# Token numbers for the output scatter taken from the sorted table instead of a row tag; index copies moved to the Scalar engine; expert-phase Vector step reordered

A Trainium2 kernel in raw Bass, reviewed for correctness before it was run.

## The reference

~~~python
import numpy as np
import jax
import jax.numpy as jnp
def _softmax(x, axis=-1):
    return jax.nn.softmax(x, axis=axis)
def _gelu(x):
    return jax.nn.gelu(x, approximate=True)
def _silu(x):
    return jax.nn.silu(x)
def _sigmoid(x):
    return jax.nn.sigmoid(x)
def _layernorm(x, axis=-1, eps=1e-05):
    m = jnp.mean(x, axis=axis, keepdims=True)
    v = jnp.var(x, axis=axis, keepdims=True)
    return (x - m) / jnp.sqrt(v + eps)
def _scatter_add(tgt, idx, src, axis=0):
    return tgt.at[idx].add(src)
def _segment_sum(src, seg, n):
    return jax.ops.segment_sum(src, seg, n)
kernel_name = 'mk_seq_postln_d1_jaxref_r8_9c6664'
def setup_inputs(seed: int=0):
    np.random.seed(seed)
    _w = jnp.asarray
    def _L0_attn_setup():
        import jax, jax.numpy as jnp
        import numpy as np
        DIM = 128
        key = jax.random.key(seed)
        kx, kw = jax.random.split(key)
        x = jax.random.normal(kx, (4, 256, DIM), dtype=jnp.float32)
        W_qkv = jax.random.normal(kw, (3 * DIM, DIM), dtype=jnp.float32) * DIM ** (-0.5)
        return {'x': x, 'W_qkv': W_qkv}
    _L0_attn_in = _L0_attn_setup()
    def _L0_ffn_setup():
        import jax, jax.numpy as jnp
        import numpy as np
        E, K, D, H = (8, 2, 128, 256)
        B, S = (1, 128)
        def _grouped_swiglu(x_sorted, counts, w1, w2, w3):
            if hasattr(jax.lax, 'ragged_dot'):
                gs = counts.astype(jnp.int32)
                h = jax.nn.silu(jax.lax.ragged_dot(x_sorted, w1, gs)) * jax.lax.ragged_dot(x_sorted, w3, gs)
                return jax.lax.ragged_dot(h, w2, gs)
            pos = jnp.arange(x_sorted.shape[0])
            eid = jnp.searchsorted(jnp.cumsum(counts), pos, side='right')
            out = jnp.zeros((x_sorted.shape[0], w2.shape[-1]), x_sorted.dtype)
            for e in range(w1.shape[0]):
                xm = jnp.where((eid == e)[:, None], x_sorted, 0.0)
                he = jax.nn.silu(xm @ w1[e]) * (xm @ w3[e])
                out = out + he @ w2[e]
            return out
        key = jax.random.key(seed)
        k0, k1, k2, k3, k4 = jax.random.split(key, 5)
        sD = 1.0 / np.sqrt(D)
        sH = 1.0 / np.sqrt(H)
        return {'hidden_states': jax.random.normal(k0, (B, S, D), jnp.float32), 'gate_w': jax.random.normal(k1, (E, D), jnp.float32) * sD, 'w1': jax.random.normal(k2, (E, D, H), jnp.float32) * sD, 'w2': jax.random.normal(k3, (E, H, D), jnp.float32) * sH, 'w3': jax.random.normal(k4, (E, D, H), jnp.float32) * sD}
    _L0_ffn_in = _L0_ffn_setup()
    _d = {'L0_attn_x': _L0_attn_in['x'], 'L0_attn_W_qkv': _L0_attn_in['W_qkv'], 'L0_ffn_gate_w': _L0_ffn_in['gate_w'], 'L0_ffn_w1': _L0_ffn_in['w1'], 'L0_ffn_w2': _L0_ffn_in['w2'], 'L0_ffn_w3': _L0_ffn_in['w3']}
    _x0 = _d['L0_attn_x']
    _d['L0_attn_x'] = jax.random.normal(jax.random.fold_in(jax.random.key(seed), 1), (32, 256, 128), dtype=_x0.dtype)
    del _x0
    return _d
def reference(L0_attn_x, L0_attn_W_qkv, L0_ffn_gate_w, L0_ffn_w1, L0_ffn_w2, L0_ffn_w3):
    def _L0_attn_ref(x, W_qkv):
        import jax, jax.numpy as jnp
        import numpy as np
        DIM = 128
        qkv = jnp.einsum('bnd,ed->bne', x, W_qkv)
        B, N, _ = qkv.shape
        qkv = qkv.reshape(B, N, 3, DIM).transpose(2, 0, 1, 3)
        q, k, v = (qkv[0], qkv[1], qkv[2])
        scale = DIM ** (-0.5)
        attn = jnp.einsum('bnd,bmd->bnm', q * scale, k)
        attn = jax.nn.softmax(attn, axis=-1)
        out = jnp.einsum('bnm,bmd->bnd', attn, v)
        return out
    def _L0_ffn_ref(hidden_states, gate_w, w1, w2, w3):
        import jax, jax.numpy as jnp
        import numpy as np
        E, K, D, H = (8, 2, 128, 256)
        B, S = (1, 128)
        def _grouped_swiglu(x_sorted, counts, w1, w2, w3):
            if hasattr(jax.lax, 'ragged_dot'):
                gs = counts.astype(jnp.int32)
                h = jax.nn.silu(jax.lax.ragged_dot(x_sorted, w1, gs)) * jax.lax.ragged_dot(x_sorted, w3, gs)
                return jax.lax.ragged_dot(h, w2, gs)
            pos = jnp.arange(x_sorted.shape[0])
            eid = jnp.searchsorted(jnp.cumsum(counts), pos, side='right')
            out = jnp.zeros((x_sorted.shape[0], w2.shape[-1]), x_sorted.dtype)
            for e in range(w1.shape[0]):
                xm = jnp.where((eid == e)[:, None], x_sorted, 0.0)
                he = jax.nn.silu(xm @ w1[e]) * (xm @ w3[e])
                out = out + he @ w2[e]
            return out
        x = hidden_states.reshape(-1, D)
        N = x.shape[0]
        scores = jax.nn.softmax(x @ gate_w.T, axis=-1)
        top_scores, sel = jax.lax.top_k(scores, K)
        sel_flat = sel.T.reshape(-1)
        scores_flat = top_scores.T.reshape(-1)
        order = jnp.argsort(sel_flat, stable=True)
        tok_sorted = order % N
        scores_sorted = scores_flat[order]
        counts = jnp.bincount(sel_flat, length=E)
        x_sorted = x[tok_sorted]
        y = _grouped_swiglu(x_sorted, counts, w1, w2, w3)
        weighted = y * scores_sorted[:, None]
        out = jnp.zeros((N, D), x.dtype).at[tok_sorted].add(weighted)
        return out.reshape(hidden_states.shape)
    x = L0_attn_x
    x = _layernorm(x + _L0_attn_ref(x, L0_attn_W_qkv), axis=-1)
    x = _layernorm(x + _L0_ffn_ref(x, L0_ffn_gate_w, L0_ffn_w1, L0_ffn_w2, L0_ffn_w3), axis=-1)
    return x
_drawn_inputs = setup_inputs
def setup_inputs(seed=0):
    import zlib
    import numpy as np
    out = dict(_drawn_inputs(seed))
    spreads = {}
    factors = {}
    for name, (base, spread) in spreads.items():
        noise = np.random.default_rng([zlib.crc32(name.encode()), seed]).standard_normal(out[name].shape)
        drawn = base * np.exp(spread * noise) if base else spread * noise
        out[name] = jnp.asarray(drawn.astype(out[name].dtype))
    for name, factor in factors.items():
        out[name] = (out[name] * factor).astype(out[name].dtype)
    return out
~~~

## The kernel before

This version passed the check below.

Parts that the change does not touch are left out, as marked.

~~~python
from contextlib import ExitStack
import concourse.bass as bass
from concourse import mybir
F32 = mybir.dt.float32
BF16 = mybir.dt.bfloat16
I32 = mybir.dt.int32
U32 = mybir.dt.uint32
ALU = mybir.AluOpType
ACT = mybir.ActivationFunctionType
X = mybir.AxisListType.X
P = 128
EPS = 1e-5
class At:
    def __init__(self, quarter, offset):
        self.quarter, self.offset = quarter, offset
    def __add__(self, n):
        return At(self.quarter, self.offset + n)
    def __sub__(self, n):
        return At(self.quarter, self.offset - n)
    @property
    def number(self):
        return self.quarter * 4 + self.offset
# ... lines 23 to 28 left out
    @property
    def turn(self):
        return self.quarter + self.offset // 4
    def valid(self, count):
        return not isinstance(self.quarter, int) or 0 <= self.number < count
def wait(engine, semaphore, value):
    if not isinstance(value, int) or value > 0:
        engine.wait_ge(semaphore, value)
def steps(engine, first_whole, last_whole, last, step):
    turns = (last_whole + 1 - first_whole) // 4
    for n in range(first_whole):
        step(At(0, n))
    with engine.Fori(0, turns) as turn:
        for n in range(4):
            step(At(turn, first_whole + n))
    for n in range(first_whole + 4 * turns, last + 1):
        step(At(0, n))
def pair_path(experts):
    path, start = [], 1
    for a in range(experts - 1):
        rest = [b for b in range(a + 1, experts) if b != start]
        path += [(a, b) for b in [start] + rest]
        start = path[-1][1] if path[-1][1] > a + 1 else experts - 1
    assert len(set(path)) == experts * (experts - 1) // 2
    assert all(set(p) & set(q) for p, q in zip(path, path[1:]))
    return path
def attention_moe(nc, x, w_qkv, gate_w, w1, w2, w3, out):
    BATCHES, N, D = x.shape
    E, _, H = w1.shape
    C = N // P
    TILES = BATCHES * C
    TOKENS = BATCHES * N
    K = 2
    HC = H // P
    PATH = pair_path(E)
    PAIRS = len(PATH)
    ROW = D + E + 1
    TAG = D + E
    BLOCKS = TOKENS // P
    ITEMS = (K * BLOCKS + PAIRS - 1 + 1) // 2 * 2
    DONE_LAG = PAIRS // 2 + 1
    GROUP = 8
    SCALE = float(D) ** -0.5
    WE = 2 * H
    assert D == P and N == 2 * P and H == 2 * P and BATCHES % 4 == 0 and BLOCKS % 4 == 0 and BLOCKS <= P
    assert K * BLOCKS + PAIRS - 1 <= ITEMS and TILES % GROUP == 0
    assert 2 * DONE_LAG >= K + PAIRS - 1
    x_tiles = x.rearrange("b (c p) d -> b p c d", p=P)
    out_rows = out.rearrange("b n d -> (b n) d")
    rows_dram = nc.dram_tensor("rows", [TOKENS, ROW], F32, kind="Internal").ap()
    row_tiles = rows_dram.rearrange("(b c p) r -> b p c r", p=P, c=C)
    with ExitStack() as ctx:
        def sb(name, shape, dt=F32):
            return ctx.enter_context(nc.sbuf_tensor(name, shape, dt))
        def sem(name):
            return ctx.enter_context(nc.semaphore(name))
        def sems(name, n):
            return [sem(f"{name}{i}") for i in range(n)]
        ident = sb("ident", [P, P])
        before = sb("before", [P, P], BF16)
        ones = sb("ones", [P, P], BF16)
        expert_i = sb("expert_i", [P, E], I32)
        expert_f = sb("expert_f", [P, E])
        one_i = sb("one_i", [P, E], I32)
        bit_i = sb("bit_i", [P, E], I32)
        bit_f = sb("bit_f", [P, E])
        code_i = sb("code_i", [P, PAIRS], I32)
        code_f = sb("code_f", [P, PAIRS])
        has_i = sb("has_i", [P, E, PAIRS], I32)
        has_f = sb("has_f", [P, E, PAIRS])
        item_i = sb("item_i", [P, ITEMS], I32)
        item_f = sb("item_f", [P, ITEMS])
        slot_i = sb("slot_i", [P, BLOCKS], I32)
        slot_f = sb("slot_f", [P, BLOCKS])
        edge_i = sb("edge_i", [P, 1], I32)
        lane_i = sb("lane_i", [P, 1], I32)
        edge_f = sb("edge_f", [P, 2])
        eps_col = sb("eps_col", [P, C])
        minus_half = sb("minus_half", [P, C])
        var = sb("var", [P, C])
        zeros = sb("zeros", [P, PAIRS])
        w_in = sb("w_in", [P, 3, D])
        wqk = sb("wqk", [P, D])
# ... lines 112 to 127 left out
        rstd = sb("rstd", [P, 2, C])
        x1 = sb("x1", [P, 4, C, ROW])
        x1T = sb("x1T", [P, 2, N])
        top = sb("top", [P, 2, C, 8])
# ... lines 132 to 192 left out
        bank = [ctx.enter_context(nc.psum_tensor(f"bank{i}", [P, 512], F32)) for i in range(8)]
# ... lines 194 to 253 left out
        rowhot_ready = sem("rowhot_ready")
        blkhot_ready = sem("blkhot_ready")
        tiles_put = sem("tiles_put")
        lanes_put = sem("lanes_put")
        group_done = sem("group_done")
        scan_ready = sem("scan_ready")
        blocks_before = sem("blocks_before")
        npast_ready = sem("npast_ready")
        cells_ready = sem("cells_ready")
        aimed = sem("aimed")
        items_known = sem("items_known")
        gathered = sems("gathered", 4)
        turned = sem("turned")
        w_placed = sem("w_placed")
        h_ready = sem("h_ready")
        act_ready = sem("act_ready")
        gated_ready = sem("gated_ready")
        y_ready = sem("y_ready")
        summed = sem("summed")
        stats2_ready = sem("stats2_ready")
        mv2_ready = sem("mv2_ready")
        rstd2_ready = sem("rstd2_ready")
        res_ready = sem("res_ready")
        stored = sems("stored", 4)
        POOL_CONSTANTS = 12 + PAIRS
        WHOLE = (6, 29)
        LAST = BATCHES - 1 + 5
        STEPS = ITEMS // 2
        WHOLE2 = (DONE_LAG + 3, BLOCKS - 5)
        assert WHOLE2[0] % 2 == 0
        LAST2 = BLOCKS - 1 + DONE_LAG + 2
        def load_values(engine, registers, table, tops):
            engine.load(registers, table)
            return [nc.s_assert_within(engine.snap(r), 0, top, skip_runtime_bounds_check_because=
                                       "an item's expert is below E, its block at most BLOCKS")
                    for r, top in zip(registers, tops)]
        TOP_EXPERT = (E - 1) * WE
        TOP_BLOCK = BLOCKS * P
        TOP_COLUMN = BLOCKS * ROW
        block = ctx.enter_context(nc.Block())
        @block.sync
        def _(sp):
            sp.dma_start(w_in[:], w_qkv.rearrange("(j e) d -> e j d", e=P)).then_inc(w_loaded, 16)
            sp.dma_start(gate_in[:], gate_w).then_inc(w_loaded, 16)
            def load(b):
                wait(sp, hid_ready, (b - 3).number)
                sp.dma_start(xin[:, b.slot], x_tiles[b.number]).then_inc(x_loaded[b.slot], 16)
            def keep(b):
                sp.wait_ge(scored, (b + 1).number)
                sp.dma_start(row_tiles[b.number], x1[:, b.slot]).then_inc(rows_stored[b.slot], 16)
            def step(i):
                if (i + 2).valid(BATCHES):
                    load(i + 2)
                if (i - 5).valid(BATCHES):
                    keep(i - 5)
                if isinstance(i.quarter, int) and i.number == 2:
                    sp.dma_start(w13[:, :, 0, :], w1.rearrange("e d h -> d e h")).then_inc(e_loaded, 16)
                if isinstance(i.quarter, int) and i.number == 4:
                    sp.dma_start(w13[:, :, 1, :], w3.rearrange("e d h -> d e h")).then_inc(e_loaded, 16)
                if isinstance(i.quarter, int) and i.number == 5:
                    for c in range(HC):
                        sp.dma_start(w2s[:, :, c * D:(c + 1) * D],
                                     w2.rearrange("e (c h) d -> c h e d", h=P)[c]).then_inc(e_loaded, 16)
            load(At(0, 0))
            load(At(0, 1))
            steps(sp, *WHOLE, LAST, step)
        @block.gpsimd
        def _(pool):
            pool.memset(ident[:], 0.0).then_inc(made, 1)
            pool.wait_ge(made, 1)
            pool.affine_select(out=ident[:], in_=ident[:], compare_op=ALU.not_equal, fill=1.0,
                               base=0, pattern=[[-1, P]], channel_multiplier=1).then_inc(made, 1)
            pool.memset(before[:], 1.0).then_inc(made, 1)
            pool.memset(ones[:], 1.0).then_inc(made, 1)
            pool.wait_ge(made, 3)
            pool.affine_select(out=before[:], in_=before[:], compare_op=ALU.is_gt, fill=0.0,
                               base=0, pattern=[[1, P]], channel_multiplier=-1).then_inc(made, 1)
            pool.iota(expert_i[:], [[1, E]], 0, 0).then_inc(made, 1)
            pool.iota(item_i[:], [[1, ITEMS]], 0, 0).then_inc(made, 1)
            pool.iota(slot_i[:], [[P, BLOCKS]], 0, 1).then_inc(made, 1)
            pool.iota(edge_i[:], [[0, 1]], 0, P).then_inc(made, 1)
            pool.iota(lane_i[:], [[0, 1]], 0, 1).then_inc(made, 1)
            pool.memset(eps_col[:], EPS).then_inc(made, 1)
            pool.memset(minus_half[:], -0.5).then_inc(made, 1)
            for q, (a, b) in enumerate(PATH):
                pool.memset(code_i[:, q:q + 1], (1 << a) + (1 << b)).then_inc(made, 1)
            def deviation(b):
                pool.wait_ge(mv_ready, (b + 1).number * C)
                pool.tensor_tensor(var[:, 0:C], mv[:, b.half, :, 1], eps_col[:, 0:C], ALU.add).then_inc(var_ready, 1)
# ... lines 343 to 345 left out
            def score_rows(b):
# ... lines 347 to 349 left out
                pool.wait_ge(chosen_ready, (b + 1).number)
                pool.tensor_tensor(weight[:], chosen[:], expd[:, b.slot], ALU.mult).then_inc(weight_ready, 1)
                pool.wait_ge(weight_ready, (b + 1).number)
                pool.tensor_tensor(x1[:, b.slot, :, D:D + E], weight[:],
                                   rtotal[:, b.slot, :, None].broadcast_to([P, C, E]), ALU.mult)\
                    .then_inc(scored, 1)
            def see(b):
# ... lines 357 to 363 left out
            def keep_pairs(b):
                pool.tensor_tensor(pairhot_all[:, bass.ds(b.number * C, C), :], pairhot[:, b.slot],
                                   pairhot[:, b.slot], ALU.mult).then_inc(pairs_kept, 1)
            def step(i):
                if (i - 2).valid(BATCHES):
# ... lines 369 to 371 left out
                if (i - 5).valid(BATCHES):
                    score_rows(i - 5)
                    keep_pairs(i - 5)
            pool.wait_ge(made, POOL_CONSTANTS)
            pool.wait_ge(made_v, 1)
            steps(pool, *WHOLE, LAST, step)
            for g in range(TILES // GROUP):
                pool.wait_ge(blkhot_ready, g + 1)
                pool.tensor_tensor(blktok[:, g % 2, :, 0, :], blkhot[:, g % 2],
                                   tiles_bf[:, g * GROUP:(g + 1) * GROUP, None].broadcast_to([P, GROUP, BLOCKS]),
                                   ALU.mult).then_inc(tiles_put, 1)
            for s in range(4):
                pool.wait_ge(rows_stored[s], BATCHES // 4 * 16)
            def gather(n):
                pool.wait_ge(aimed, (n + 1).number)
                pool.sem_inc(pool_turns)
                pool.indirect_dma_start(
                    out=row_in[:, n.slot, :], out_offset=None, in_=rows_dram,
                    in_offset=bass.IndirectOffsetOnAxis(ap=aim_at[:, n.slot, :], axis=0))\
                    .then_inc(gathered[n.slot], 16)
            def deviation2(f):
                pool.wait_ge(mv2_ready, (f + 1).number)
                pool.tensor_tensor(var[:, 0:1], mv2[:, f.slot, 1:2], eps_col[:, 0:1], ALU.add).then_inc(var2_ready, 1)
                pool.wait_ge(var2_ready, (f + 1).number)
                pool.tensor_tensor(rstd2[:, f.slot, :], var[:, 0:1], minus_half[:, 0:1], ALU.pow)\
                    .then_inc(rstd2_ready, 1)
            def scatter_out(f):
                pool.wait_ge(res_ready, (f + 1).number)
                pool.sem_inc(pool_turns)
                pool.indirect_dma_start(
                    out=out_rows, in_=res[:, f.slot, :], in_offset=None,
                    out_offset=bass.IndirectOffsetOnAxis(ap=token[:, f.slot, :], axis=0))\
                    .then_inc(stored[f.slot], 16)
            def step2(m):
                if (m + 4).valid(BLOCKS):
                    gather(m + 4)
                if (m - DONE_LAG - 2).valid(BLOCKS):
                    scatter_out(m - DONE_LAG - 2)
                if (m - DONE_LAG).valid(BLOCKS):
                    deviation2(m - DONE_LAG)
            for n in range(4):
                gather(At(0, n))
            steps(pool, *WHOLE2, LAST2, step2)
            for s in range(4):
                pool.wait_ge(stored[s], BLOCKS // 4 * 16)
        @block.scalar
        def _(act):
            act.preload_act_table(ACT.Exp)
            act.wait_ge(prep_ps, 1)
            act.activation(wqk[:], bank[0][:, 0:D], ACT.Copy, scale=SCALE).then_inc(prep_sb, 1)
            act.wait_ge(prep_ps, 2)
            act.activation(wvT[:], bank[1][:, 0:D], ACT.Copy).then_inc(prep_sb, 1)
            act.wait_ge(prep_ps, 3)
            act.activation(gateT[:], bank[2][:, 0:E], ACT.Copy).then_inc(prep_sb, 1)
            act.wait_ge(made_v, 3)
            def keep_xT(b):
                act.wait_ge(xT_ready, (b + 1).number)
                act.activation(xT[:, b.half], xT_ps, ACT.Copy).then_inc(xT_kept, 1)
            def keep_yv(b):
                act.wait_ge(yv_ready, (b + 1).number)
                act.activation(yv[:, b.half].rearrange("p j n -> p (j n)"), yv_ps, ACT.Copy)\
                    .then_inc(yv_kept, 1)
            def exponent(b):
                act.wait_ge(nmax_ready, (b + 1).number)
                for c in range(C):
                    act.activation(prob[:, b.half, c, :], s_ps[:, c, :], ACT.Exp,
                                   bias=nmax[:, b.half, c:c + 1],
                                   accum_out=psum_[:, b.half, c:c + 1]).then_inc(prob_ready, 1)
            def keep_pT(b):
                act.wait_ge(pT_ready, (b + 1).number)
                act.activation(probT[:, b.half], pT_ps, ACT.Copy).then_inc(pT_kept, 1)
            def keep_x1T(b):
                act.wait_ge(x1T_ready, (b + 1).number)
                act.activation(x1T[:, b.half], x1T_ps, ACT.Copy).then_inc(x1T_kept, 1)
                act.activation(x1[:, b.slot, :, TAG], slot_f[:, bass.ds(b.number * C, C)], ACT.Copy)
            def exponent_logits(b):
                act.wait_ge(shifted_ready, (b + 1).number)
                for c in range(C):
                    act.activation(expd[:, b.slot, c, :], shifted[:, b.half, c, :], ACT.Exp,
                                   accum_out=total[:, b.slot, c:c + 1]).then_inc(expd_ready, 1)
            def step(i):
                if (i - 5).valid(BATCHES):
                    exponent_logits(i - 5)
                if (i - 1).valid(BATCHES):
# ... lines 456 to 462 left out
                if (i + 1).valid(BATCHES):
                    keep_xT(i + 1)
            keep_xT(At(0, 0))
            steps(act, *WHOLE, LAST, step)
            act.preload_act_table(ACT.Silu)
            for g in range(TILES // GROUP):
                act.wait_ge(blkhot_ready, g + 1)
                act.activation(blktok[:, g % 2, :, 1, :], blkhot[:, g % 2], ACT.Copy, scale=lane_f[:, 0:1])\
                    .then_inc(lanes_put, 1)
            def keep_block(n):
                act.activation(xT_all[:, bass.ds(n.number, 1), :], blkT_ps[n.half][:, None, 0:P], ACT.Copy)
                act.activation(rows_all[:, bass.ds(n.number, 1), :], row_in[:, n.slot, None, :], ACT.Copy)
            def silu(m, k):
                act.wait_ge(h_ready, (m.number * 2) + (k + 1))
                act.activation(act1[:, k], h_ps[k][:, 0:HC * P], ACT.Silu).then_inc(act_ready, 1)
            def place_w(k, expert):
                act.activation(w_now[:, k], w13_flat[:, bass.ds(expert, WE)], ACT.Copy).then_inc(w_placed, 1)
            experts = [act.alloc_register(f"expert{k}") for k in range(4)]
            expert = []
            def step2(m):
                if m.half == 0 and (m + 1).valid(STEPS):
                    expert[:] = load_values(act, experts, act_tab[0:1, bass.ds((m + 1).number * 2, 4)],
                                            [TOP_EXPERT] * 4)
                for k in range(2):
                    if m.valid(STEPS):
                        silu(m, k)
                    if (m + 1).valid(STEPS):
                        place_w(k, expert[m.half * 2 + k])
                if (m + 2).valid(BLOCKS):
                    keep_block(m + 2)
            for n in range(2):
                act.wait_ge(turned, n + 1)
                keep_block(At(0, n))
            act.wait_ge(e_loaded, 16 * (2 + HC))
            act.wait_ge(items_known, 1)
            expert[:] = load_values(act, experts, act_tab[0:1, 0:4], [TOP_EXPERT] * 4)
            for k in range(2):
                place_w(k, expert[k])
            steps(act, *WHOLE2, LAST2, step2)
        @block.tensor
        def _(pe):
            pe.wait_ge(w_loaded, 32)
            pe.wait_ge(made, 2)
            pe.matmul(bank[0][:, 0:D], w_in[:, 0, :], w_in[:, 1, :], start=True, stop=True).then_inc(prep_ps, 1)
            pe.transpose(bank[1][:, 0:D], w_in[:, 2, :], ident[:]).then_inc(prep_ps, 1)
            pe.transpose(bank[2][:, 0:E], gate_in[:, :], ident[0:E, 0:E]).then_inc(prep_ps, 1)
            pe.wait_ge(prep_sb, 3)
            pe.wait_ge(made, 5)
            pe.wait_ge(made_v, 1)
            def turn_x(b):
                pe.wait_ge(x_loaded[b.slot], 16 * (b.turn + 1))
                for c in range(C):
                    ins = pe.transpose(xT_ps[:, c * P:(c + 1) * P], xin[:, b.slot, c, :], ident[:])
# ... lines 516 to 523 left out
            def weigh(b):
                pe.wait_ge(pT_kept, (b + 1).number)
                wait(pe, hid_ready, b.number)
                for c in range(C):
                    for m in range(C):
# ... lines 529 to 557 left out
            def route(b):
                pe.wait_ge(x1T_kept, (b + 1).number)
                wait(pe, best_ready, b.number)
                for c in range(C):
                    ins = pe.matmul(logit_ps[:, c, :], x1T[:, b.half, c * P:(c + 1) * P], gateT[:],
                                    start=True, stop=True)
                ins.then_inc(logit_ready, 1)
            def step(i):
                if (i - 2).valid(BATCHES):
                    weigh(i - 2)
                if (i - 5).valid(BATCHES):
                    if not (i - 2).valid(BATCHES):
                        pe.wait_ge(hid_ready, BATCHES)
                        wait(pe, picked_ready, (i - 5).number)
                    rank(i - 5)
                if i.valid(BATCHES):
# ... lines 574 to 604 left out
            def turn_block(n):
                pe.wait_ge(gathered[n.slot], 16 * (n.turn + 1))
                pe.transpose(blkT_ps[n.half][:, 0:P], row_in[:, n.slot, 0:D], ident[:]).then_inc(turned, 1)
            def up(m, k, column):
                wait(pe, gated_ready, m.number * 2 + (k - 1))
                pe.wait_ge(w_placed, m.number * 2 + (k + 1))
                for c in range(2 * HC):
# ... lines 612 to 623 left out
            def step2(m):
                if m.half == 0 and m.valid(STEPS + 1):
                    value[:] = load_values(pe, items, pe_tab[:].rearrange("o i j -> o (i j)")[
                        0:1, bass.ds(m.number * 4, 8)], [TOP_EXPERT, TOP_BLOCK] * 4)
                for k in range(2):
                    if m.valid(STEPS):
                        up(m, k, value[4 * m.half + 2 * k + 1])
                    if k == 0 and (m + 2).valid(BLOCKS):
                        turn_block(m + 2)
                    if (m - 1).valid(STEPS):
                        if not m.valid(STEPS):
                            pe.wait_ge(gated_ready, ITEMS - 1 + k)
                        down(m - 1, k, value[4 * m.half + 2 * k])
            turn_block(At(0, 0))
            turn_block(At(0, 1))
            pe.wait_ge(items_known, 2)
            steps(pe, *WHOLE2, LAST2, step2)
        @block.vector
        def _(ve):
            ve.memset(seen[:], 0.0).then_inc(made_v, 1)
            ve.memset(zeros[:], 0.0)
            ve.memset(one_i[:], 1)
            ve.memset(rows_all[:, BLOCKS, :], 0.0)
            ve.memset(xT_all[:, BLOCKS, :], 0.0)
            ve.memset(pe_tab[:], 0)
            ve.memset(act_tab[:], 0)
            ve.memset(ve_tab[:], 0).then_inc(made_v, 1)
            ve.wait_ge(made, POOL_CONSTANTS)
            ve.wait_ge(made_v, 2)
            ve.tensor_copy(slot_f[:], slot_i[:]).then_inc(made_v, 1)
            ve.tensor_copy(item_f[:], item_i[:])
            ve.tensor_copy(tiles_bf[:], item_i[:, 0:TILES])
            ve.tensor_copy(lane_f[:], lane_i[:])
            ve.tensor_copy(expert_f[:], expert_i[:])
            ve.tensor_copy(code_f[:], code_i[:])
            ve.tensor_copy(edge_f[:, 0:1], edge_i[:])
            ve.tensor_scalar(edge_f[:, 1:2], edge_i[:], float(P), None, ALU.add)
            ve.tensor_tensor(bit_i[:], one_i[:], expert_i[:], ALU.logical_shift_left)
            ve.tensor_tensor(has_i[:], code_i[:, None, :].broadcast_to([P, E, PAIRS]),
                             expert_i[:, :, None].broadcast_to([P, E, PAIRS]), ALU.logical_shift_right)\
                .then_inc(made_v, 1)
            ve.wait_ge(made_v, 4)
            ve.tensor_scalar(has_i[:], has_i[:], 1, None, ALU.bitwise_and)
            ve.tensor_copy(bit_f[:], bit_i[:]).then_inc(made_v, 1)
            ve.wait_ge(made_v, 5)
            ve.tensor_copy(has_f[:], has_i[:]).then_inc(made_v, 1)
            ve.wait_ge(made_v, 6)
            def row_max(b):
                ve.wait_ge(s_ready, (b + 1).number)
                ve.tensor_reduce(nmax[:, b.half, :], s_ps, X, ALU.max, negate=True).then_inc(nmax_ready, 1)
            def choose_a(b):
                if isinstance(b.quarter, int) and b.number == 0:
                    ve.wait_ge(logit_ready, 1)
                for c in range(C):
# ... lines 678 to 692 left out
            def choose_d(b):
                ve.wait_ge(onehot_ready, (b + 1).number)
                ve.tensor_tensor(bits[:], onehot[:, b.slot], bit_f[:, None, None, :].broadcast_to([P, C, K, E]),
                                 ALU.mult).then_inc(bits_ready, 1)
            def choose_e(b):
                ve.wait_ge(bits_ready, (b + 1).number)
# ... lines 699 to 705 left out
            def place_a(b):
                ve.wait_ge(rank_ready, (b + 1).number)
                if (b + 1).valid(BATCHES):
                    ve.wait_ge(logit_ready, (b + 2).number)
                ve.tensor_tensor(picked[:], rank_ps, pairhot[:, b.slot], ALU.mult).then_inc(picked_ready, 1)
            def place_b(b):
                ve.wait_ge(picked_ready, (b + 1).number)
# ... lines 713 to 721 left out
            def residual(b):
                ve.wait_ge(rinv_ready, (b + 1).number)
                ve.wait_ge(o_ready, (b + 1).number)
                ve.wait_ge(x_loaded[b.slot], 16 * (b.turn + 1))
                for c in range(C):
                    ins = ve.scalar_tensor_tensor(out=hid[:, b.half, c, :], in0=o_ps[:, c, :],
# ... lines 728 to 730 left out
            def statistics(b):
                ve.wait_ge(hid_ready, (b + 1).number)
                for c in range(C):
                    ve.bn_stats(stats[:, c, :], hid[:, b.half, c, :]).then_inc(stats_ready, 1)
            def aggregate(b):
                for c in range(C):
                    ve.bn_aggr(mv[:, b.half, c, :], stats[:, c, :]).then_inc(mv_ready, 1)
            def normalise(b):
                ve.wait_ge(rstd_ready, (b + 1).number)
                wait(ve, rows_stored[b.slot], b.turn * 16)
                for c in range(C):
                    ins = ve.tensor_scalar(x1[:, b.slot, c, 0:D], hid[:, b.half, c, :],
# ... lines 743 to 786 left out
            tabled(ve.tensor_tensor_scan(upto[:], count[:], zeros[:], 0.0, ALU.add, ALU.add))
            tabled(ve.tensor_tensor(start[:], upto[:], count[:], ALU.subtract))
            ve.wait_ge(pairs_kept, BATCHES)
            ve.wait_ge(ranked, BATCHES)
            tabled(ve.tensor_tensor(started[:], pairhot_all[:], start[:, None, :].broadcast_to([P, TILES, PAIRS]),
                                    ALU.mult))
            tabled(ve.tensor_reduce(pos_f[:], started[:], X, ALU.add))
            tabled(ve.tensor_tensor(pos_i[:], pos_f[:], rank_all[:], ALU.add))
# ... lines 795 to 798 left out
            for g in range(TILES // GROUP):
                wait(ve, group_done, g - 1)
                ve.tensor_tensor(blkhot[:, g % 2], item_f[:, None, 0:BLOCKS].broadcast_to([P, GROUP, BLOCKS]),
                                 posblk[:, g * GROUP:(g + 1) * GROUP, None].broadcast_to([P, GROUP, BLOCKS]),
                                 ALU.is_equal).then_inc(blkhot_ready, 1)
                ve.tensor_tensor(rowhot[:, g % 2], item_f[:, None, 0:P].broadcast_to([P, GROUP, P]),
                                 posrow[:, g * GROUP:(g + 1) * GROUP, None].broadcast_to([P, GROUP, P]),
                                 ALU.is_equal).then_inc(rowhot_ready, 1)
            ve.wait_ge(group_done, TILES // GROUP)
            tabled(ve.tensor_copy(sorted_f[:], bank[2][:, BLOCKS:2 * BLOCKS]))
            tabled(ve.scalar_tensor_tensor(out=sorted_f[:], in0=bank[2][:, 0:BLOCKS], scalar=float(P),
                                           in1=sorted_f[:], op0=ALU.mult, op1=ALU.add))
            def aim(n):
                ve.tensor_scalar(aim_at[:, n.slot, :], sorted_f[:, bass.ds(n.number, 1)], 1.0, None, ALU.mult)\
                    .then_inc(aimed, 1)
            for n in range(4):
                aim(At(0, n))
            tabled(ve.tensor_scalar(below[:], start[0:BLOCKS], edge_f[0:BLOCKS, 1:2], None, ALU.is_lt))
            tabled(ve.scalar_tensor_tensor(out=inside[:], in0=upto[0:BLOCKS], scalar=edge_f[0:BLOCKS, 0:1],
                                           in1=below[:], op0=ALU.is_gt, op1=ALU.mult))
            tabled(ve.tensor_tensor(among[:], has_f[0:BLOCKS], inside[:, None, :].broadcast_to([BLOCKS, E, PAIRS]),
                                    ALU.mult))
            tabled(ve.tensor_reduce(active[:], among[:], X, ALU.max))
            ve.tensor_tensor_scan(scan[:], active[:], zeros[0:BLOCKS, 0:E], 0.0, ALU.add, ALU.add)\
                .then_inc(scan_ready, 1)
            ve.wait_ge(scan_ready, 1)
            ve.wait_ge(blocks_before, 1)
            tabled(ve.tensor_tensor(cells[:], scan[:], bank[0][0:BLOCKS, 0:1].broadcast_to([BLOCKS, E]), ALU.add))
            tabled(ve.tensor_tensor(past[:], cells[:, None, :].broadcast_to([BLOCKS, ITEMS, E]),
                                    item_f[0:BLOCKS, :, None].broadcast_to([BLOCKS, ITEMS, E]), ALU.is_le))
            with nc.allow_low_precision(reason="counts up to 8"):
                ve.tensor_reduce(npast[:], past[:], X, ALU.add).then_inc(npast_ready, 1)
            ve.wait_ge(cells_ready, 1)
            tabled(ve.tensor_copy(cell_i[:], bank[1][0:1, 0:ITEMS]))
            ve.tensor_scalar(act_tab[:, 0:ITEMS], cell_i[:], E - 1, WE.bit_length() - 1,
                             ALU.bitwise_and, ALU.logical_shift_left).then_inc(items_known, 1)
            ve.tensor_scalar(exp_i[:], cell_i[:], E - 1, None, ALU.bitwise_and)
            tabled(ve.tensor_scalar(blk_i[:], cell_i[:], E.bit_length() - 1, None, ALU.logical_shift_right))
            ve.tensor_copy(pe_tab[:, 2:ITEMS + 2, 0], act_tab[:, 0:ITEMS])
            ve.tensor_scalar(pe_tab[:, 0:ITEMS, 1], blk_i[:], float(P), None, ALU.mult).then_inc(items_known, 1)
            tabled(ve.tensor_scalar(ve_tab[:, 2:ITEMS + 2, 0], blk_i[:], float(ROW), None, ALU.mult))
            tabled(ve.scalar_tensor_tensor(out=ve_tab[:, 2:ITEMS + 2, 1], in0=exp_i[:], scalar=float(D),
                                           in1=ve_tab[:, 2:ITEMS + 2, 0], op0=ALU.add, op1=ALU.add))
            def multiply(m, k):
                ve.wait_ge(act_ready, m.number * 2 + (k + 1))
                ve.tensor_tensor(gated[:, 2 * m.half + k], act1[:, k], h_ps[k][:, HC * P:2 * HC * P], ALU.mult)\
                    .then_inc(gated_ready, 1)
            def add_up(m, k, column, score):
                ve.wait_ge(y_ready, m.number * 2 + (k + 1))
                wait(ve, summed, m.number * 2 + k)
                rows = rows_flat[:, bass.ds(column, D)]
                ve.scalar_tensor_tensor(out=rows, in0=y_ps[2 * m.half + k][:, 0:D],
                                        scalar=rows_flat[:, bass.ds(score, 1)], in1=rows,
                                        op0=ALU.mult, op1=ALU.add).then_inc(summed, 1)
            def statistics2(f):
                if f.valid(BLOCKS) and isinstance(f.quarter, int) and f.number + DONE_LAG > STEPS:
                    ve.wait_ge(summed, ITEMS)
                else:
                    ve.wait_ge(summed, (f + DONE_LAG).number * 2)
                ve.bn_stats(stats2[:, f.half, :], rows_all[:, bass.ds(f.number, 1), 0:D].rearrange("p o d -> p (o d)"))\
                    .then_inc(stats2_ready, 1)
            def finish(f):
                ve.wait_ge(rstd2_ready, (f + 1).number)
                wait(ve, stored[f.slot], f.turn * 16)
                ve.tensor_scalar(token[:, f.slot, :], rows_flat[:, bass.ds(f.number * ROW + TAG, 1)], 1.0, None,
                                 ALU.mult)
                ve.tensor_scalar(res[:, f.slot, :], rows_flat[:, bass.ds(f.number * ROW, D)],
                                 mv2[:, f.slot, 0:1], rstd2[:, f.slot, :], ALU.subtract, ALU.mult)\
                    .then_inc(res_ready, 1)
            def aggregate2(f):
                ve.bn_aggr(mv2[:, f.slot, :], stats2[:, f.half, :]).then_inc(mv2_ready, 1)
            items = [ve.alloc_register(f"item{k}_{what}") for k in range(4) for what in ("column", "score")]
            value = []
            def step2(m):
                if m.half == 0 and m.valid(STEPS + 1):
                    value[:] = load_values(ve, items, ve_tab[:].rearrange("o i j -> o (i j)")[
                        0:1, bass.ds(m.number * 4, 8)], [TOP_COLUMN, TOP_COLUMN + ROW - 1] * 4)
                for k in range(2):
                    if m.valid(STEPS):
                        multiply(m, k)
                    if k == 0 and (m + 4).valid(BLOCKS):
                        aim(m + 4)
                    if (m - 1).valid(STEPS):
                        add_up(m - 1, k, value[4 * m.half + 2 * k], value[4 * m.half + 2 * k + 1])
                if (m - DONE_LAG).valid(BLOCKS):
                    statistics2(m - DONE_LAG)
                    ve.wait_ge(stats2_ready, (m - DONE_LAG + 1).number)
                if (m - DONE_LAG - 1).valid(BLOCKS):
                    finish(m - DONE_LAG - 1)
                if (m - DONE_LAG).valid(BLOCKS):
                    aggregate2(m - DONE_LAG)
            steps(ve, *WHOLE2, LAST2, step2)
_INS = ["L0_attn_x", "L0_attn_W_qkv", "L0_ffn_gate_w", "L0_ffn_w1", "L0_ffn_w2", "L0_ffn_w3"]
def kernel(**inputs):
    import numpy as _np
    import concourse.bacc as _bacc
    from concourse import mybir as _mybir
    from concourse.bass_utils import run_bass_kernel_spmd as _run
    nc = _bacc.Bacc("TRN2", target_bir_lowering=False, num_devices=1)
    arrays, args = {}, []
    for name in _INS:
        a = _np.ascontiguousarray(inputs[name])
        arrays[f"in_{name}_dram"] = a
        args.append(nc.dram_tensor(f"in_{name}_dram", a.shape, _mybir.dt.from_np(a.dtype), kind="ExternalInput").ap())
    shape = inputs["L0_attn_x"].shape
    args.append(nc.dram_tensor("out_0_dram", shape, _mybir.dt.float32, kind="ExternalOutput").ap())
    attention_moe(nc, *args)
    r = _run(nc, [arrays], core_ids=[0])
    return r.results[0]["out_0_dram"]
~~~

## The change

Each stored row used to carry its token number in an extra column so that the finished row could be scattered home. The sorted table `sorted_f` already holds that number, so the column, its constants and its copies are dropped. The Scalar engine now writes both index buffers, `aim_at` for the gathers and `token` for the scatters, which takes small instructions off the Vector engine. The closing layernorm runs one step later, so that its statistics fall under the wait that `add_up` already makes, and the row slices use simpler address expressions.

~~~diff
--- before.py
+++ after.py
@@ -61,10 +61,9 @@
     K = 2
     HC = H // P
     PATH = pair_path(E)
     PAIRS = len(PATH)
-    ROW = D + E + 1
-    TAG = D + E
+    ROW = D + E
     BLOCKS = TOKENS // P
     ITEMS = (K * BLOCKS + PAIRS - 1 + 1) // 2 * 2
     DONE_LAG = PAIRS // 2 + 1
     GROUP = 8
@@ -97,10 +96,8 @@
         has_i = sb("has_i", [P, E, PAIRS], I32)
         has_f = sb("has_f", [P, E, PAIRS])
         item_i = sb("item_i", [P, ITEMS], I32)
         item_f = sb("item_f", [P, ITEMS])
-        slot_i = sb("slot_i", [P, BLOCKS], I32)
-        slot_f = sb("slot_f", [P, BLOCKS])
         edge_i = sb("edge_i", [P, 1], I32)
         lane_i = sb("lane_i", [P, 1], I32)
         edge_f = sb("edge_f", [P, 2])
         eps_col = sb("eps_col", [P, C])
@@ -259,9 +256,11 @@
         scan_ready = sem("scan_ready")
         blocks_before = sem("blocks_before")
         npast_ready = sem("npast_ready")
         cells_ready = sem("cells_ready")
+        sorted_ready = sem("sorted_ready")
         aimed = sem("aimed")
+        token_ready = sem("token_ready")
         items_known = sem("items_known")
         gathered = sems("gathered", 4)
         turned = sem("turned")
         w_placed = sem("w_placed")
@@ -274,15 +273,15 @@
         mv2_ready = sem("mv2_ready")
         rstd2_ready = sem("rstd2_ready")
         res_ready = sem("res_ready")
         stored = sems("stored", 4)
-        POOL_CONSTANTS = 12 + PAIRS
+        POOL_CONSTANTS = 11 + PAIRS
         WHOLE = (6, 29)
         LAST = BATCHES - 1 + 5
         STEPS = ITEMS // 2
         WHOLE2 = (DONE_LAG + 3, BLOCKS - 5)
         assert WHOLE2[0] % 2 == 0
-        LAST2 = BLOCKS - 1 + DONE_LAG + 2
+        LAST2 = BLOCKS - 1 + DONE_LAG + 3
         def load_values(engine, registers, table, tops):
             engine.load(registers, table)
             return [nc.s_assert_within(engine.snap(r), 0, top, skip_runtime_bounds_check_because=
                                        "an item's expert is below E, its block at most BLOCKS")
@@ -329,9 +328,8 @@
             pool.affine_select(out=before[:], in_=before[:], compare_op=ALU.is_gt, fill=0.0,
                                base=0, pattern=[[1, P]], channel_multiplier=-1).then_inc(made, 1)
             pool.iota(expert_i[:], [[1, E]], 0, 0).then_inc(made, 1)
             pool.iota(item_i[:], [[1, ITEMS]], 0, 0).then_inc(made, 1)
-            pool.iota(slot_i[:], [[P, BLOCKS]], 0, 1).then_inc(made, 1)
             pool.iota(edge_i[:], [[0, 1]], 0, P).then_inc(made, 1)
             pool.iota(lane_i[:], [[0, 1]], 0, 1).then_inc(made, 1)
             pool.memset(eps_col[:], EPS).then_inc(made, 1)
             pool.memset(minus_half[:], -0.5).then_inc(made, 1)
@@ -395,8 +393,9 @@
                 pool.wait_ge(var2_ready, (f + 1).number)
                 pool.tensor_tensor(rstd2[:, f.slot, :], var[:, 0:1], minus_half[:, 0:1], ALU.pow)\
                     .then_inc(rstd2_ready, 1)
             def scatter_out(f):
+                pool.wait_ge(token_ready, (f + 1).number)
                 pool.wait_ge(res_ready, (f + 1).number)
                 pool.sem_inc(pool_turns)
                 pool.indirect_dma_start(
                     out=out_rows, in_=res[:, f.slot, :], in_offset=None,
@@ -404,12 +403,12 @@
                     .then_inc(stored[f.slot], 16)
             def step2(m):
                 if (m + 4).valid(BLOCKS):
                     gather(m + 4)
-                if (m - DONE_LAG - 2).valid(BLOCKS):
-                    scatter_out(m - DONE_LAG - 2)
-                if (m - DONE_LAG).valid(BLOCKS):
-                    deviation2(m - DONE_LAG)
+                if (m - DONE_LAG - 3).valid(BLOCKS):
+                    scatter_out(m - DONE_LAG - 3)
+                if (m - DONE_LAG - 1).valid(BLOCKS):
+                    deviation2(m - DONE_LAG - 1)
             for n in range(4):
                 gather(At(0, n))
             steps(pool, *WHOLE2, LAST2, step2)
             for s in range(4):
@@ -422,9 +421,8 @@
             act.wait_ge(prep_ps, 2)
             act.activation(wvT[:], bank[1][:, 0:D], ACT.Copy).then_inc(prep_sb, 1)
             act.wait_ge(prep_ps, 3)
             act.activation(gateT[:], bank[2][:, 0:E], ACT.Copy).then_inc(prep_sb, 1)
-            act.wait_ge(made_v, 3)
             def keep_xT(b):
                 act.wait_ge(xT_ready, (b + 1).number)
                 act.activation(xT[:, b.half], xT_ps, ACT.Copy).then_inc(xT_kept, 1)
             def keep_yv(b):
@@ -442,9 +440,8 @@
                 act.activation(probT[:, b.half], pT_ps, ACT.Copy).then_inc(pT_kept, 1)
             def keep_x1T(b):
                 act.wait_ge(x1T_ready, (b + 1).number)
                 act.activation(x1T[:, b.half], x1T_ps, ACT.Copy).then_inc(x1T_kept, 1)
-                act.activation(x1[:, b.slot, :, TAG], slot_f[:, bass.ds(b.number * C, C)], ACT.Copy)
             def exponent_logits(b):
                 act.wait_ge(shifted_ready, (b + 1).number)
                 for c in range(C):
                     act.activation(expd[:, b.slot, c, :], shifted[:, b.half, c, :], ACT.Exp,
@@ -474,23 +471,38 @@
                 act.activation(rows_all[:, bass.ds(n.number, 1), :], row_in[:, n.slot, None, :], ACT.Copy)
             def silu(m, k):
                 act.wait_ge(h_ready, (m.number * 2) + (k + 1))
                 act.activation(act1[:, k], h_ps[k][:, 0:HC * P], ACT.Silu).then_inc(act_ready, 1)
+            def aim(n):
+                act.activation(aim_at[:, n.slot, :], sorted_f[:, bass.ds(n.number, 1)], ACT.Copy).then_inc(aimed, 1)
+            def address(f):
+                act.activation(token[:, f.slot, :], sorted_f[:, bass.ds(f.number, 1)], ACT.Copy)\
+                    .then_inc(token_ready, 1)
             def place_w(k, expert):
                 act.activation(w_now[:, k], w13_flat[:, bass.ds(expert, WE)], ACT.Copy).then_inc(w_placed, 1)
             experts = [act.alloc_register(f"expert{k}") for k in range(4)]
             expert = []
             def step2(m):
                 if m.half == 0 and (m + 1).valid(STEPS):
                     expert[:] = load_values(act, experts, act_tab[0:1, bass.ds((m + 1).number * 2, 4)],
                                             [TOP_EXPERT] * 4)
+                f = m - DONE_LAG - 1
+                if f.valid(BLOCKS):
+                    wait(act, stored[f.slot], f.turn * 16)
                 for k in range(2):
                     if m.valid(STEPS):
                         silu(m, k)
                     if (m + 1).valid(STEPS):
                         place_w(k, expert[m.half * 2 + k])
                 if (m + 2).valid(BLOCKS):
                     keep_block(m + 2)
+                if (m + 4).valid(BLOCKS):
+                    aim(m + 4)
+                if f.valid(BLOCKS):
+                    address(f)
+            act.wait_ge(sorted_ready, 1)
+            for n in range(4):
+                aim(At(0, n))
             for n in range(2):
                 act.wait_ge(turned, n + 1)
                 keep_block(At(0, n))
             act.wait_ge(e_loaded, 16 * (2 + HC))
@@ -649,10 +661,9 @@
             ve.memset(act_tab[:], 0)
             ve.memset(ve_tab[:], 0).then_inc(made_v, 1)
             ve.wait_ge(made, POOL_CONSTANTS)
             ve.wait_ge(made_v, 2)
-            ve.tensor_copy(slot_f[:], slot_i[:]).then_inc(made_v, 1)
-            ve.tensor_copy(item_f[:], item_i[:])
+            ve.tensor_copy(item_f[:], item_i[:]).then_inc(made_v, 1)
             ve.tensor_copy(tiles_bf[:], item_i[:, 0:TILES])
             ve.tensor_copy(lane_f[:], lane_i[:])
             ve.tensor_copy(expert_f[:], expert_i[:])
             ve.tensor_copy(code_f[:], code_i[:])
@@ -807,13 +818,9 @@
             ve.wait_ge(group_done, TILES // GROUP)
             tabled(ve.tensor_copy(sorted_f[:], bank[2][:, BLOCKS:2 * BLOCKS]))
             tabled(ve.scalar_tensor_tensor(out=sorted_f[:], in0=bank[2][:, 0:BLOCKS], scalar=float(P),
                                            in1=sorted_f[:], op0=ALU.mult, op1=ALU.add))
-            def aim(n):
-                ve.tensor_scalar(aim_at[:, n.slot, :], sorted_f[:, bass.ds(n.number, 1)], 1.0, None, ALU.mult)\
-                    .then_inc(aimed, 1)
-            for n in range(4):
-                aim(At(0, n))
+            ve.sem_inc(sorted_ready)
             tabled(ve.tensor_scalar(below[:], start[0:BLOCKS], edge_f[0:BLOCKS, 1:2], None, ALU.is_lt))
             tabled(ve.scalar_tensor_tensor(out=inside[:], in0=upto[0:BLOCKS], scalar=edge_f[0:BLOCKS, 0:1],
                                            in1=below[:], op0=ALU.is_gt, op1=ALU.mult))
             tabled(ve.tensor_tensor(among[:], has_f[0:BLOCKS], inside[:, None, :].broadcast_to([BLOCKS, E, PAIRS]),
@@ -849,45 +856,46 @@
                 rows = rows_flat[:, bass.ds(column, D)]
                 ve.scalar_tensor_tensor(out=rows, in0=y_ps[2 * m.half + k][:, 0:D],
                                         scalar=rows_flat[:, bass.ds(score, 1)], in1=rows,
                                         op0=ALU.mult, op1=ALU.add).then_inc(summed, 1)
+            def done_rows(f, width):
+                if isinstance(f.quarter, int):
+                    return rows_flat[:, f.number * ROW:f.number * ROW + width]
+                return rows_flat[:, f.offset * ROW:][:, bass.ds(f.quarter * (4 * ROW), width)]
             def statistics2(f):
-                if f.valid(BLOCKS) and isinstance(f.quarter, int) and f.number + DONE_LAG > STEPS:
-                    ve.wait_ge(summed, ITEMS)
-                else:
-                    ve.wait_ge(summed, (f + DONE_LAG).number * 2)
-                ve.bn_stats(stats2[:, f.half, :], rows_all[:, bass.ds(f.number, 1), 0:D].rearrange("p o d -> p (o d)"))\
-                    .then_inc(stats2_ready, 1)
+                ve.bn_stats(stats2[:, f.half, :], done_rows(f, D)).then_inc(stats2_ready, 1)
             def finish(f):
                 ve.wait_ge(rstd2_ready, (f + 1).number)
                 wait(ve, stored[f.slot], f.turn * 16)
-                ve.tensor_scalar(token[:, f.slot, :], rows_flat[:, bass.ds(f.number * ROW + TAG, 1)], 1.0, None,
-                                 ALU.mult)
-                ve.tensor_scalar(res[:, f.slot, :], rows_flat[:, bass.ds(f.number * ROW, D)],
-                                 mv2[:, f.slot, 0:1], rstd2[:, f.slot, :], ALU.subtract, ALU.mult)\
-                    .then_inc(res_ready, 1)
+                ve.tensor_scalar(res[:, f.slot, :], done_rows(f, D), mv2[:, f.slot, 0:1], rstd2[:, f.slot, :],
+                                 ALU.subtract, ALU.mult).then_inc(res_ready, 1)
             def aggregate2(f):
                 ve.bn_aggr(mv2[:, f.slot, :], stats2[:, f.half, :]).then_inc(mv2_ready, 1)
             items = [ve.alloc_register(f"item{k}_{what}") for k in range(4) for what in ("column", "score")]
             value = []
             def step2(m):
                 if m.half == 0 and m.valid(STEPS + 1):
                     value[:] = load_values(ve, items, ve_tab[:].rearrange("o i j -> o (i j)")[
                         0:1, bass.ds(m.number * 4, 8)], [TOP_COLUMN, TOP_COLUMN + ROW - 1] * 4)
-                for k in range(2):
-                    if m.valid(STEPS):
-                        multiply(m, k)
-                    if k == 0 and (m + 4).valid(BLOCKS):
-                        aim(m + 4)
-                    if (m - 1).valid(STEPS):
-                        add_up(m - 1, k, value[4 * m.half + 2 * k], value[4 * m.half + 2 * k + 1])
-                if (m - DONE_LAG).valid(BLOCKS):
-                    statistics2(m - DONE_LAG)
-                    ve.wait_ge(stats2_ready, (m - DONE_LAG + 1).number)
-                if (m - DONE_LAG - 1).valid(BLOCKS):
-                    finish(m - DONE_LAG - 1)
-                if (m - DONE_LAG).valid(BLOCKS):
-                    aggregate2(m - DONE_LAG)
+                f = m - DONE_LAG - 1
+                if m.valid(STEPS):
+                    multiply(m, 0)
+                if (m - 1).valid(STEPS):
+                    add_up(m - 1, 0, value[4 * m.half], value[4 * m.half + 1])
+                if f.valid(BLOCKS):
+                    if f.number == ITEMS // 2 - DONE_LAG if isinstance(f.quarter, int) else False:
+                        ve.wait_ge(summed, ITEMS)
+                    statistics2(f)
+                if m.valid(STEPS):
+                    multiply(m, 1)
+                if (m - 1).valid(STEPS):
+                    add_up(m - 1, 1, value[4 * m.half + 2], value[4 * m.half + 3])
+                if f.valid(BLOCKS):
+                    ve.wait_ge(stats2_ready, (f + 1).number)
+                if (f - 1).valid(BLOCKS):
+                    finish(f - 1)
+                if f.valid(BLOCKS):
+                    aggregate2(f)
             steps(ve, *WHOLE2, LAST2, step2)
 _INS = ["L0_attn_x", "L0_attn_W_qkv", "L0_ffn_gate_w", "L0_ffn_w1", "L0_ffn_w2", "L0_ffn_w3"]
 def kernel(**inputs):
     import numpy as _np
~~~

## The check

The check is the build for the chip, then a run in the instruction-level simulator with its race detector on. The run must end, and the outputs must be finite and agree with the reference within bounds. The ways it can end:

A. it passes
B. a data race: two accesses to the same memory (SBUF, PSUM or DRAM) that nothing orders, a PSUM bank conflict among them
C. a semaphore race: a wait that different increments can meet, or an increment or clear that is not ordered with a wait and can change what the wait sees
D. deadlock or hang: instructions wait on each other for ever, whether the build finds the cycle, the simulator stops, or the run times out
E. NaN or inf turns up in an output or on the way
F. wrong values: finite, but they differ from the reference by more than the check allows
G. a read of memory that was never written or still holds another tile's data, or an access out of bounds
H. the build refuses the kernel: no space, an operand or instruction that the hardware rules do not allow, or a check of the builder such as low-precision accumulation
I. the chip stops the program with an error

## The review, before the run

Sizes: BLOCKS = 64, ITEMS = 156, STEPS = 78, DONE_LAG = 15, WHOLE2 = (18, 59), LAST2 = 81. The loop covers m = 18..57 and the static tail 58..81.

**Token value.** The old tag was `slot_f[p, block]` = 128·block + p, which is the row's index in `rows_dram`. `sorted_f` holds the index used to gather that row, so the two are equal. Values stay below 8192 and are exact in fp32. The Copy to the index dtype on ScalarE is a new form, a small build risk.

**ROW = 136.** `x1[:, b.slot]` is fully written before `keep` stores it: columns 0..127 by `normalise`, 128..135 by `score_rows`. The score address is column + D + expert, at most column + 135, which matches TOP_COLUMN + ROW - 1.

**Constant counts.** One iota is gone, and 11 + 28 increments of `made` remain. `made_v` still reaches 3 through the `item_f` copy. The Scalar wait on `made_v` protected only `slot_f`; `lane_f` is covered by `blkhot_ready`.

**sorted_ready.** `ve.sem_inc` is a sequencer increment, so by itself it proves no completion. The write before it is inside `tabled`, after which the old code read `sorted_f` at once, so `tabled` must wait for completion. This is safe.

**aim_at and row_in reuse.** `aim(m + 4)` overwrites the slot of gather m. It follows `silu(m, 1)`, which waits for `h_ready` from `up(m, 1)`. That comes after `turn_block(m)`, which waited on `gathered`. `keep_block(m)` ran two Scalar steps earlier, so the new gather into `row_in` is also safe.

**token reuse.** `wait(act, stored[f.slot], f.turn * 16)` precedes `address(f)`, so scatter f-4 has landed. `scatter_out` waits for `token_ready` and `res_ready`. `finish(f)` waits for the same `stored` count, so no two scatters on one semaphore are in flight together.

**Statistics without their own wait (least trusted).** `statistics2(f)`, f = m-16, needs `summed` ≥ 2(f+15) = 2(m-1). `add_up(m - 1, 0)`, just before it, waits for exactly that.
- At m = 78, f = 62 needs 154, and `add_up(77, 0)` waits for 154.
- At m = 79, f = 63 has no `add_up`; the test `f.number == ITEMS // 2 - DONE_LAG` is 63 and waits for 156.
- The unfinished `add_up(m - 1, 0)` is item 2f+30. Blocks up to f own at most 2f+29 items, indices 0..2f+28, so it writes a later block. `add_up(m - 1, 1)` beside `finish(f - 1)` is equally disjoint.
- A detector treating dynamic slices as whole tensors would object, but the previous version already ran `keep_block` writes unordered with `add_up` on `rows_all`.

**stats2, mv2, rstd2.** `aggregate2(f-2)` is known complete through `rstd2_ready` in the previous step's `finish(f-2)`. Pool's `scatter_out(m-18)` waits for `finish(m-18)` before `deviation2(m-16)` reuses the slot of m-20.

**PSUM.** The relative order of `multiply` and `add_up` is unchanged, so reuse of `y_ps` and `h_ps` is as before. The new Scalar copies touch SBUF only.

**Deadlock.** Scalar step m waits for scatter m-20, issued in Pool step m-2. That needs `address` from Scalar step m-4 and `finish` from Vector step m-3. Pool step m needs `aim(m + 4)` from Scalar step m. Vector step m needs `deviation2` from Pool step m-1. Each dependency points to an earlier step or to earlier work in the same step, so there is no cycle.

**Tail and indices.** `finish(63)` is at m = 80 and `scatter_out(63)` at m = 81 = LAST2; Pool's last wait is 16 scatters per slot. In the loop the smallest offset, m-18, is 0. `done_rows` computes offset·ROW + quarter·4·ROW = number·ROW, well inside `rows_flat`.

Chances: A 88%, B 4%, C 1%, D 2%, E 0.5%, F 1%, G 0.5%, H 2.5%, I 0.5%.

Forecast: A

## The result

The version passed the check.

## Why

No run with a part left out is shown, so the account rests on the code and on the pass.

**The token's value.** The removed `slot_f` held 128·block + lane, written into the row before it was stored. Block n is gathered with lane addresses copied from column n of `sorted_f`. `address(f)` copies the same column into `token`, so the scatter sends each row to the number it was fetched from. All values are below 8192 and exact in fp32.

**Statistics without a wait of their own.** With DONE_LAG = 15, f = m - 16. The old code waited for `summed` ≥ 2(f + 15), which with the new f is 2(m - 1). `add_up(m - 1, 0)` now stands just before `statistics2(f)` and waits for exactly that through `wait(ve, summed, m.number * 2 + k)`.

Blocks up to f own at most 2(f + 1) + 27 = 2f + 29 items. The add still in flight is item 2f + 30, which belongs to a later block. At m = 79 there is no `add_up`; `f.number == ITEMS // 2 - DONE_LAG` is 63 = 63, and the Vector engine waits for all 156.

Had f stayed at m - DONE_LAG, the old threshold would have been 2m, and the item count asks for 2m - 1, where only 2(m - 1) was awaited. The statistics could then have read a row before its last addition.

**Reuse of `token`.** `wait(act, stored[f.slot], f.turn * 16)` precedes `address(f)`, so the scatter that last used the slot has landed. On the other side, `pool.wait_ge(token_ready, (f + 1).number)` orders the scatter after the write. Without the Scalar wait, nothing local would hold the new address back from a scatter in flight.

**Reuse of `aim_at` and `row_in`.** `aim(m + 4)` follows `silu(m, 1)`. Its `h_ready` comes from the PE after `turn_block(m)`, which waited on `gathered`. `keep_block(m)` ran two Scalar steps earlier on the same queue, so the next gather finds both buffers free. Every m that aims is at most 59, below STEPS = 78, so that `silu` always exists.

**Handing over `sorted_f`.** `ve.sem_inc(sorted_ready)` stands on no producing instruction. It is sound only if `tabled` has already waited for its instruction. The body of `tabled` is among the left-out lines. The old `aim` read `sorted_f` directly after it with no further wait, which supports this.

**Statistics buffers.** `aggregate2(f - 2)` is complete before `statistics2(f)` writes the same half of `stats2`, because `finish(f - 2)` in the step before waited on `rstd2_ready`. Pool's `scatter_out(m - 18)` waits for `finish(m - 18)`, so `rstd2` of block m - 20 has been read before `deviation2(m - 16)` overwrites its slot.

**Counts.** One iota went, and `POOL_CONSTANTS` fell to 11 + 28 = 39. Left at 40, every wait on it would hang. `made_v` still reaches 3 because the increment moved to the `item_f` copy. LAST2 rose to 81, the step of `scatter_out(63)`; left at 80, Pool's last wait on `stored` would never be met.

**Row layout.** All 136 columns of `x1` are written before the store. A score address is at most TOP_COLUMN + 135, which equals the declared bound.

The pass does not show which of these orders the race detector relied on. It also says nothing about whether the new order is faster.

## On a chip

The simulator pass leaves open whether ScalarE's Copy to the index dtype gives the same integers on silicon; nothing shown tests that, though the values are whole and small. The bare `ve.sem_inc(sorted_ready)` also deserves a look: the Trainium skill's PSUM page says that an increment on a sequencer instruction does not signal completion of earlier engine work, so safety there rests on the left-out `tabled`. A chip run is not run here.

## The review in hindsight

The forecast was right. The deciding step was the count for the place it trusted least: it set the removed wait, 2(f + 15), against the one `add_up(m - 1, 0)` makes, 2(m - 1). It then checked the two closing steps, m = 78 and m = 79, where the pattern changes. It went on to show by item number that the addition still in flight belongs to a later block, so no overlap remained even without a wait.

The deadlock check was also done with step offsets: Scalar step m on Pool step m - 2, and that in turn on Scalar step m - 4 and Vector step m - 3. This matters because the change gave the Scalar engine a new wait on a DMA that Pool issues.

For `sorted_ready` it saw that a bare increment proves nothing by itself. It inferred from the old direct read that `tabled` waits, which is a fair inference from the lines available. No real flaw stands out.

## What to carry to other kernels

When a wait is removed because another instruction already waits, compute both thresholds for the same trip. Check also the trips at the end where the covering instruction no longer runs.

When a small copy moves to another engine, list every buffer whose reuse the old engine's order protected, and find the new order for each.

A semaphore increment that stands alone should be traced back to the wait or the explicit drain that makes the preceding write complete.
